# A change to a kernel

A Trainium2 kernel in raw Bass. Each change is traced through the code before it is run; then its result is given, and at the end why.

## The inputs

From the reference program:

~~~python
kernel_name = 'mk_hybrid_d1_jaxref_r8_3f8856'
~~~

The reference program's inputs, by name, type and shape:

~~~text
L0_attn_a_x: float32 [2, 1024, 128]
L0_attn_a_norm_w: float32 [128]
L0_attn_a_in_proj_w: float32 [512, 128]
L0_attn_a_conv_w: float32 [256, 1, 4]
L0_attn_a_conv_b: float32 [256]
L0_attn_a_x_proj_w: float32 [40, 256]
L0_attn_a_dt_proj_w: float32 [256, 8]
L0_attn_a_dt_proj_b: float32 [256]
L0_attn_a_A_log: float32 [256, 16]
L0_attn_a_D: float32 [256]
L0_attn_a_out_proj_w: float32 [128, 256]
L0_attn_b_norm_w: float32 [128]
L0_attn_b_in_proj_w: float32 [772, 128]
L0_attn_b_conv_w: float32 [512, 4]
L0_attn_b_conv_b: float32 [512]
L0_attn_b_dt_bias: float32 [4]
L0_attn_b_A_log: float32 [4]
L0_attn_b_D: float32 [4]
L0_attn_b_ssm_norm_w: float32 [256]
L0_attn_b_out_proj_w: float32 [128, 256]
L0_attn_b_post_norm_w: float32 [128]
L0_attn_b_gate_w: float32 [384, 128]
L0_attn_b_up_w: float32 [384, 128]
L0_attn_b_down_w: float32 [128, 384]
L0_ffn_gate_weight: float32 [8, 128]
L0_ffn_shared_gate_up: float32 [1876, 128]
L0_ffn_shared_down: float32 [128, 938]
L0_ffn_experts_gate_up: float32 [8, 1876, 128]
L0_ffn_experts_down: float32 [8, 128, 938]
~~~

## The kernel

This version passes the check below. Parts that the changes do not touch are left out, as marked.

~~~python
import itertools
from contextlib import ExitStack
import numpy as np
import concourse.bass as bass
from concourse import mybir
F32 = mybir.dt.float32
F32R = mybir.dt.float32r
I32 = mybir.dt.int32
ALU = mybir.AluOpType
ACT = mybir.ActivationFunctionType
AX = mybir.AxisListType
P = 128
BATCH, SEQ = 2, 1024
T = BATCH * SEQ
CH = 512
NCH = T // CH
# ... lines 17 to 30 left out
TOP = 2
TT = T // P
TILES = NI + 1
RING = 3
GATHERS = 8
SLOT_TILES = (TOP * T + EXPERTS * (P - 1)) // P
# ... lines 37 to 56 left out
def cols(c):
    return slice(c * CH, (c + 1) * CH)
def load_stage(k, d):
# ... lines 60 to 64 left out
    k.eye = k.sb("eye", [P, P])
    k.half = k.sb("half", [P, P])
    k.eps = k.sb("eps", [P, 4])
    k.ps = k.ctx.enter_context(nc.psum_tensor("ps", [P, 8, CH], F32))
# ... lines 69 to 87 left out
    with nc.Block() as block:
        @block.sync
        def _(sp):
            for c in range(NCH):
                sp.dma_start(k.x[:, cols(c)], d["xT"][:, cols(c)]).then_inc(k.x_loaded[c], 16)
                if c == 0:
                    sp.dma_start(k.eye[:, :], d["eye"]).then_inc(k.diagonal_loaded, 16)
# ... lines 95 to 138 left out
class Norm:
# ... lines 140 to 146 left out
    CENT, VAR = 4, 0
    def of_tensor(self, pe):
        k, nc = self.k, self.nc
        pe.wait_ge(k.cent_set, 1)
        def variance(c):
            pe.wait_ge(self.squared, c + 1)
            nc.tensor.matmul(k.ps[:, self.VAR + c, :], k.ones[:, :], self.sq_at(c), start=True, stop=True)\
                .then_inc(self.var_ready, 1)
        for c in range(NCH):
            if self.loaded is not None:
                pe.wait_ge(self.loaded[c], 16)
            nc.tensor.matmul(k.ps[:, self.CENT + c, :], k.cent[:, :], k.x[:, cols(c)], start=True, stop=True)\
# ... lines 159 to 162 left out
    def of_scalar(self, act):
        k, nc = self.k, self.nc
        def square(c):
            act.wait_ge(self.centred, c + 1)
            nc.scalar.activation(self.sq_at(c), k.ps[:, self.CENT + c, :], ACT.Square).then_inc(self.squared, 1)
        nc.scalar.preload_act_table_set(LOG_EXP)
        act.wait_ge(k.eps_set, 1)
        def joint(c):
            act.wait_ge(self.var_ready, c + 1)
            nc.scalar.activation(self.joint_at(c), k.ps[:, self.VAR + c, :], ACT.Ln, bias=self.small)\
# ... lines 173 to 175 left out
        def plain(c):
            nc.scalar.activation(self.plain_at(c), k.ps[:, self.VAR + c, :], ACT.Ln, bias=k.eps[:, 0:1])\
# ... lines 178 to 196 left out
    def keep_centred(self, dve, a, b):
        k, nc = self.k, self.nc
        for c in range(a, b):
            dve.wait_ge(self.squared, c + 1)
            nc.vector.tensor_copy(k.xn[:, cols(c)], k.ps[:, self.CENT + c, :]).then_inc(self.kept, 1)
    def scale(self, dve, a, b):
        k, nc = self.k, self.nc
        for c in range(a, b):
            dve.wait_ge(self.joint_ready, c + 1)
            nc.vector.tensor_tensor(self.place(c), k.ps[:, self.CENT + c, :], self.joint_at(c), ALU.mult)\
# ... lines 207 to 214 left out
def mixer_a_stage(k, d):
    nc, ps = k.nc, k.ps
# ... lines 217 to 232 left out
    RING = 4
# ... lines 234 to 278 left out
    with stage, nc.Block() as block:
        @block.sync
        def _(sp):
# ... lines 282 to 288 left out
            sp.dma_start(k.xn_rows[0:1, :], d["eye"][0:1, :]).then_inc(k.first_row, 16)
# ... lines 290 to 313 left out
        def _(pe):
# ... lines 315 to 397 left out
            def accumulate(m):
                g, n = divmod(m, NST)
                for f in range(FT):
# ... lines 401 to 407 left out
                    nc.tensor.matmul(ps[:, Y + f, :], k.eye[:, :], hc[:, s % WAITING, :],
# ... lines 409 to 439 left out
        def _(act):
            def both(v, c):
# ... lines 442 to 452 left out
            def softplus_exp(c):
                act.wait_ge(rest_done, (c + 1) * FT)
                nc.scalar.activation(both(du, c), both(du, c), ACT.Exp, scale=-1.0).then_inc(exp_done, 1)
            def softplus_log(c):
                act.wait_ge(exp_done, c + 1)
                nc.scalar.activation(both(du, c), both(du, c), ACT.Ln, bias=1.0).then_inc(log_done, 1)
# ... lines 459 to 479 left out
            def between(g, s):
# ... lines 481 to 489 left out
                if s == 9:
                    if c < NCH:
                        act.wait_ge(o_read, use(g, TAPS1) + 1)
                        nc.scalar.activation(both(u, c), both(u, c), ACT.Silu).then_inc(u_ready, 1)
# ... lines 494 to 497 left out
                    nc.scalar.activation(both(sz, g), both(sz, g), ACT.Silu).then_inc(z_ready, 1)
# ... lines 499 to 556 left out
        def _(dve):
# ... lines 558 to 567 left out
            def add(g):
                dve.wait_ge(o_ready, use(g + 1, PROJECT) + 1)
                dve.wait_ge(x_folded, g + 1)
                nc.vector.tensor_tensor(k.x[:, cols(g)], k.x[:, cols(g)], ps[:, O, :], ALU.add).then_inc(o_read, 1)
# ... lines 572 to 611 left out
            nc.vector.tensor_tensor(k.cent[:, :], k.eye[:, :], k.ones[:, :], ALU.subtract).then_inc(k.cent_set, 1)
# ... lines 613 to 627 left out
            for f in range(FT):
                nc.vector.tensor_scalar(skip[:, f, :], k.eye[:, :], k.vec[:, VA_D + f:VA_D + f + 1], None, ALU.mult)\
# ... lines 630 to 657 left out
        def _(pool):
            def both(v, c):
# ... lines 660 to 663 left out
            for half in range(2):
                if half:
                    pool.wait_ge(sel_set, 1)
                src = k.eye[32 * half:32 * half + 32, 32 * half:32 * half + NST]
# ... lines 668 to 682 left out
            def half_sequence(g):
                for s in range(STEPS):
# ... lines 685 to 696 left out
                    if g + 1 < NCH:
                        if s == 24:
                            pool.wait_ge(log_done, g + 2)
                            pool.wait_ge(o_read, use(g, DT1) + 1)
                            nc.gpsimd.tensor_tensor(both(delta, g + 1), both(delta, g + 1), both(du, g + 1), ALU.add)\
                                .then_inc(delta_ready, 1)
                        if s == 26:
                            pool.wait_ge(delta_ready, g + 2)
                            nc.gpsimd.tensor_tensor(both(du, g + 1), both(delta, g + 1), both(u, g + 1), ALU.mult)\
# ... lines 706 to 719 left out
def ffn_stage(k, d, which, tag, cleared, ready, out=None, logs=None, following=None):
    nc, ps = k.nc, k.ps
# ... lines 722 to 742 left out
    best, weights, slot_f, tiles_below, lane = [sb(n, [P, TOP, TT]) for n in
                                                "best weights slot_f tiles_below lane".split()]
    weight_hi, weight_lo = [sb(n, [P, TOP, TT], F32R) for n in ("weight_hi", "weight_lo")]
    total, upto, keep, more = [sb(n, [P, EXPERTS, TT]) for n in "total upto keep more".split()]
    tiles, tiles_upto = [sb(n, [P, EXPERTS]) for n in ("tiles", "tiles_upto")]
    past = sb("past", [1, SLOT_TILES, EXPERTS - 1])
    found = sb("found", [1, SLOT_TILES])
    H0 = HALVES[0]
    gates = work[:, 0:2 * H0].rearrange("p (h m) -> p h m", h=2)
    cross = work[:, 2 * H0:2 * H0 + 2 * P].rearrange("p (b m) -> p b m", b=2)
    xt = rounded[:, 2 * H0 + 2 * P:2 * H0 + 6 * P].rearrange("p (v b m) -> p v b m", v=2, b=2)
    tokens = work[:, :].rearrange("p (t m) -> p t m", m=P)
    PAIRS, SLOTS = TOP * TT, SLOT_TILES + 1
    spots = ring[:, RING - 1, 0:3 * PAIRS * SLOTS].rearrange("p (b w j) -> p b w j", b=PAIRS, w=3)
    passed = raw_ring[:, RING - 1, 3 * PAIRS * SLOTS:3 * PAIRS * SLOTS + PAIRS * (SLOTS + 1)]\
        .rearrange("p (b j) -> p b j", b=PAIRS)
    lanes = lane_rows[:, 0:PAIRS, :]
    both = rows[:, 0:PAIRS, :].rearrange("p (a t) m -> p a t m", a=TOP)
    x_loaded = k.gathered
    def gathered(j):
        before = len(range(j % GATHERS, SLOT_TILES, GATHERS))
        return 16 * (j // GATHERS + 1 + which * before)
    w_loaded = sems(" ".join(f"w_loaded{b}" for b in range(RING)))
    out_loaded = sems(" ".join(f"out_loaded{g}" for g in range(NCH)))
    plain_loaded, centred, squared, var_ready, log_done, rstd_ready, normed, x_high, x_low, logits_ready, tokens_turned, \
        tokens_copied, rows_stored, step, exp_ready, chosen_ready, counts_ready, spots_ready, found_ready, \
        source_ready, share_ready, table_ready, w_high, w_ready, g_ready, gu_ready, silu_done, prod_done, high_ready, \
        low_ready, summed, x_added, rest_zero, x_turned, xt_high, xt_low, gates_ready, ups_ready, gates_silu, \
        prods_ready, prods_turned, q_high, q_low, cross_ready, outs_ready, both_ready, tokens_ready, out_added, \
        stored = sems(
            "plain_loaded centred squared var_ready log_done rstd_ready normed x_high x_low logits_ready tokens_turned "
            "tokens_copied rows_stored router_step exp_ready chosen_ready counts_ready spots_ready found_ready "
            "source_ready share_ready table_ready w_high w_ready g_ready gu_ready silu_done prod_done high_ready "
            "low_ready summed x_added rest_zero x_turned xt_high xt_low gates_ready ups_ready gates_silu "
            "prods_ready prods_turned q_high q_low cross_ready outs_ready both_ready tokens_ready out_added "
            "stored")
    if following is not None:
        next_centred, next_squared, next_var, next_loaded, next_log = sems(
            "next_centred next_squared next_var next_loaded next_log")
    sent = k.outputs_sent
    sent_before = 16 * SLOT_TILES * which
# ... lines 784 to 790 stand in the diff
    LAST_ROWS = UT + 2
    PLAIN, COUNT, FIND, SOURCES = 19, 7, 20, 20
    done = 0 if logs is not None else ready
    CENT = (0, 1, 2, 3) if logs is None else (0, 1, 7, 4)
    VAR = (5, 6, 7, 4) if logs is None else (5, 6, 3, 1)
    def pace(q):
        return 0 if q <= 3 else 5 if q < 9 else 1 if q < PLAIN else 3
    plain_dn = prods[:, 1, :].rearrange("p (i m) -> p i m", i=TILES)
    def split(n):
        return max(0, n - PLAIN)
    L = EXPERTS
    N = TT * EXPERTS
    FOUND = 3 * N
    at = L + TT
    thresholds = k.fc[:, L:at]
    numbers = k.fc[0:1, at:at + SLOT_TILES]
    ring_steps = k.fc[0:1, at + SLOT_TILES:at + SLOT_TILES + EXPERTS - 1]
    at += SLOT_TILES + EXPERTS - 1
    edges = k.fc[:, at:at + SLOTS + 1]
    lane_numbers = k.fc[:, at + SLOTS + 1:]
    def sq(c):
        return norm_sq[:, c // 2, (c % 2) * CH:(c % 2 + 1) * CH]
    def rs(c):
        if c < ready:
            return logs[:, c, :]
        return norm_rs[:, c // 2, (c % 2) * CH:(c % 2 + 1) * CH]
    def gate_at(q, m):
        return prods[0:m, 0, (q % 2) * CH:(q % 2 + 1) * CH]
    def up_at(q, m):
        return ps[0:m, UPS[q % 3], :]
    def p_at(half, q, m):
        n = (q if q < NPRE else q + 2) % 4
        return half[0:m, n // 2, (n % 2) * CH:(n % 2 + 1) * CH]
    def k_of(i):
        return P if i < NI else TAIL
    def wide(v):
        return v[:, :].unsqueeze(2).to_broadcast([P, TT, EXPERTS])
    def down_of(ring, place):
        return ring[:, place, 2 * GW:EW].rearrange("p (i h m) -> p i h m", i=TILES, h=2)
    with stage, nc.Block(no_gpsimd_drain=True) as block:
        @block.sync
        def _(sp):
            def load_expert(n):
# ... lines 834 to 852 left out
            for n in range(RING + 1, EXPERTS + 1):
                at = 2 * SLOT_TILES + n - RING
                first = sp.value_load(table[0:1, at:at + 1], min_val=1, max_val=SLOT_TILES)
# ... lines 856 to 858 left out
            for g in range(NCH):
                for a in range(TOP):
                    r = a * T + g * CH
                    sp.dma_start(both[:, a, 4 * g:4 * g + 4, :],
                                 k.token_rows[r:r + CH, :].rearrange("(t p) m -> p t m", p=P))\
                        .then_inc(out_loaded[g], 16)
            if following is not None:
                sp.dma_start(following.w_in[:, :], d["w_inB"]).then_inc(next_loaded, 16)
                sp.dma_start(following.head_rows[:, :, :].rearrange("p a b -> p (a b)"), d["headsB"].partition_broadcast(P))\
                    .then_inc(next_loaded, 16)
                sp.dma_start(following.w_out[:, :, :], d["w_outB"]).then_inc(next_loaded, 16)
                sp.wait_ge(next_loaded, 48)
            if out is not None:
                for g in range(NCH):
                    sp.wait_ge(out_added, g + 1)
# ... lines 874 to 876 left out
        def _(pool):
# ... lines 878 to 922 left out
            for g in range(NCH):
                pool.wait_ge(out_loaded[g], 16 * TOP)
                part = slice(4 * g, 4 * g + 4)
                nc.gpsimd.tensor_tensor(both[:, 0, part, :], both[:, 0, part, :], both[:, 1, part, :], ALU.add)\
                    .then_inc(both_ready, 1)
        @block.tensor
        def _(pe):
            def centre(c):
                nc.tensor.matmul(ps[:, CENT[c], :], k.cent[:, :], k.x[:, cols(c)], start=True, stop=True)\
                    .then_inc(centred, 1)
            def variance(c):
                pe.wait_ge(squared, c - ready + 1)
                nc.tensor.matmul(ps[:, VAR[c], :], k.ones[:, :], sq(c), start=True, stop=True)\
# ... lines 936 to 943 left out
            def turn_tokens(c):
                if c:
                    pe.wait_ge(tokens_copied, c)
                for t in range(4):
                    last = nc.tensor.transpose(ps[:, XT, t * P:(t + 1) * P],
                                               k.xn[:, (4 * c + t) * P:(4 * c + t + 1) * P], k.eye[:, :])
# ... lines 950 to 954 left out
            def gate_up(q):
# ... lines 956 to 958 left out
                if logs is None and q == 1:
                    pe.wait_ge(normed, 1)
                if logs is not None and q == 1:
                    pe.wait_ge(log_done, 2)
                if logs is not None and q == 2:
# ... lines 964 to 983 left out
            def down(q):
# ... lines 985 to 987 left out
                if q == 2 * TILES:
                    pe.wait_ge(x_added, 1)
                if q < PLAIN:
                    pe.wait_ge(prod_done, q + 1)
                    nc.tensor.matmul(ps[:, SUMS[c], :], plain_dn[:, i, :], p_at(norm_sq, q, P),
# ... lines 993 to 995 left out
                product(ps[:, SUMS[c], :], k.sh_dn[:, i, 0, :], k.sh_dn[:, i, 1, :],
# ... lines 997 to 1010 left out
            def turn_products(j):
# ... lines 1012 to 1014 left out
                for i in range(TILES):
                    m = LAST_ROWS if i == NI and j else P
                    last = nc.tensor.transpose(ps[0:m, TR + i // 4, (i % 4) * P:(i % 4 + 1) * P],
                                               prods[:, j % 2, i * P:i * P + m], k.eye[:, :])
# ... lines 1019 to 1024 left out
            def down_tile(j):
# ... lines 1026 to 1029 left out
                for i in range(TILES):
                    a, w = slice(i * P, (i + 1) * P), 2 * GW + 2 * i * P
                    last = nc.tensor.matmul(ps[:, Y2, 0:2 * P], q_hi[:, j % 2, a], in_ring(place, w, w + 2 * P),
                                            start=(i == 0), stop=(i == NI), skip_group_check=True)
                    if i < NI:
                        nc.tensor.matmul(ps[:, Y2, 0:P], q_lo[:, j % 2, a], in_ring(place, w, w + P),
                                         start=False, stop=False, skip_group_check=True)
                last.then_inc(summed, 1)
            def turn_row(j):
# ... lines 1039 to 1041 left out
                if j == 0:
                    pe.wait_ge(x_added, 2)
                if j == 1:
                    pe.wait_ge(x_added, 3)
                nc.tensor.transpose(ps[:, XB if j else XB0, 0:P], rows[:, j, :], k.eye[:, :]).then_inc(x_turned, 1)
# ... lines 1047 to 1071 left out
                    down_tile(j - 2)
                turn_products(j - 1)
                place = expert_of(j)
                for half in range(2):
                    expert_half(j, place, half)
            for c in range(ready, NCH):
                centre(c)
            if logs is None:
                logits_of(0)
                variance(3)
            else:
                logits_of(0)
                variance(2)
                variance(3)
            turn_tokens(0)
            pe.wait_ge(k.shared_ready, 6)
            pe.wait_ge(plain_loaded, 16)
            for q in range(NPRE):
                gate_up(q)
                if q < 3:
                    logits_of(1 + q)
                if 0 < q < NCH:
                    turn_tokens(q)
                if q == COUNT:
                    count()
                if q == FIND:
                    find_tokens()
                if q == NPRE - 1:
                    turn_row(0)
                if q >= 2:
                    down(q - 2)
            down(NPRE - 2)
            first_tile()
            pe.wait_ge(share_ready, 1)
            for j in range(1, SLOT_TILES):
                tile(j)
            down_tile(SLOT_TILES - 2)
            turn_products(SLOT_TILES - 1)
            gate_up(NPRE)
            gate_up(NPRE + 1)
# ... lines 1112 to 1133 stand in the diff
                    nc.tensor.matmul(ps[:, NEXT_CENT[c], :], k.cent[:, :], k.x[:, cols(c)], start=True, stop=True)\
                        .then_inc(next_centred, 1)
                def variance_next(c):
                    pe.wait_ge(next_squared, c + 1)
# ... lines 1138 to 1143 stand in the diff
                variance_next(1)
                centre_next(3)
                variance_next(2)
                variance_next(3)
        @block.scalar
        def _(act):
            def square(c):
                act.wait_ge(centred, c + 1 - ready)
                nc.scalar.activation(sq(c), ps[:, CENT[c], :], ACT.Square).then_inc(squared, 1)
            def log(c):
                act.wait_ge(var_ready, c + 1 - ready)
                nc.scalar.activation(rs(c), ps[:, VAR[c], :], ACT.Ln, bias=k.eps[:, 0:1]).then_inc(log_done, 1)
            def rstd(c):
                if c >= ready:
                    act.wait_ge(log_done, c + 1 - ready)
                nc.scalar.activation(rs(c), rs(c), ACT.Exp, scale=-0.5).then_inc(rstd_ready, 1)
            def split_x(c):
                if c >= done:
                    act.wait_ge(normed, c + 1 - done)
                nc.scalar.activation(x_hi[:, cols(c)], k.xn[:, cols(c)], ACT.Copy).then_inc(x_high, 1)
            def copy_tokens(c):
                act.wait_ge(tokens_turned, c + 1)
                nc.scalar.activation(tokens[:, 4 * c:4 * c + 4, :].rearrange("p t m -> p (t m)"), ps[:, XT, :], ACT.Copy)\
                    .then_inc(tokens_copied, 1)
            def silu(q):
                m = k_of(q % TILES)
                act.wait_ge(g_ready, q + 1)
                if q >= 2:
                    act.wait_ge(prod_done, q - 1)
                nc.scalar.activation(gate_at(q, m), ps[0:m, G + q % 2, :], ACT.Silu).then_inc(silu_done, 1)
            def high(q):
                m = k_of(q % TILES)
                act.wait_ge(prod_done, q + 1)
                if 4 <= q < NPRE:
                    act.wait_ge(summed, q - 3)
                if q >= NPRE:
                    act.wait_ge(summed, SLOT_TILES + max(NPRE, q - 3))
                nc.scalar.activation(p_at(q_hi, q, m), up_at(q, m), ACT.Copy).then_inc(high_ready, 1)
            def evac(j):
                for half in range(2):
# ... lines 1184 to 1206 left out
            if logs is None:
# ... lines 1208 to 1221 left out
            if logs is None:
                copy_tokens(0)
                split_x(1)
            def exponentials():
                act.wait_ge(step, 2)
                nc.scalar.activation(prob[:, :, :], logit[:, :, :], ACT.Exp).then_inc(exp_ready, 1)
            for q in range(NPRE):
                if q == NPRE - 1:
                    high(q - 1)
                silu(q)
                if logs is not None and q == 0:
                    copy_tokens(0)
                    split_x(1)
                if q == 3:
                    exponentials()
                if PLAIN < q < NPRE - 1:
                    high(q - 1)
                if 0 < q < NCH:
                    copy_tokens(q)
                if q in (4, 8):
                    split_x(1 + q // 4)
            act.wait_ge(rows_stored, 16 * TOP * NCH)
            act.wait_ge(share_ready, 1)
            turned(0)
            high(NPRE - 1)
            for j in range(SLOT_TILES):
                tile(j)
            crossed(SLOT_TILES - 2)
            evac(SLOT_TILES - 1)
            silu(NPRE)
            crossed(SLOT_TILES - 1)
            for q in range(NPRE + 1, NQ):
                silu(q)
                high(q - 1)
            high(NQ - 1)
            if following is not None:
                def square_next(c):
                    act.wait_ge(next_centred, c + 1)
                    nc.scalar.activation(work[:, cols(c)], ps[:, NEXT_CENT[c], :], ACT.Square).then_inc(next_squared, 1)
                def log_next(c):
                    act.wait_ge(next_var, c + 1)
                    nc.scalar.activation(following.joint[:, cols(c)], ps[:, NEXT_VAR[c], :], ACT.Ln, bias=k.eps[:, 2:3])\
                        .then_inc(next_log, 1)
# ... lines 1265 to 1272 stand in the diff
                log_next(1)
                rstd_next(0)
                square_next(3)
                log_next(2)
                rstd_next(1)
                log_next(3)
                rstd_next(2)
                rstd_next(3)
        @block.vector
        def _(dve):
            count = [0]
            def then(ins):
                count[0] += 1
                ins.then_inc(step, 1)
            def settled():
                dve.wait_ge(step, count[0])
            def normalise(c):
                dve.wait_ge(rstd_ready, c + 1 - done)
                nc.vector.tensor_tensor(k.xn[:, cols(c)], k.xn[:, cols(c)] if c < ready else ps[:, CENT[c], :], rs(c), ALU.mult).then_inc(normed, 1)
            def x_rest(c):
                dve.wait_ge(x_high, c + 1)
                nc.vector.tensor_tensor(x_lo[:, cols(c)], k.xn[:, cols(c)], x_hi[:, cols(c)].bitcast(F32),
                                        ALU.subtract).then_inc(x_low, 1)
            def softmax():
                dve.wait_ge(logits_ready, NCH)
                logits = ps[:, R, 0:N].rearrange("p (t e) -> p t e", e=EXPERTS)
                then(nc.vector.tensor_reduce(top[:, :], logits, AX.X, ALU.max))
                settled()
                then(nc.vector.tensor_tensor(logit[:, :, :], logits, wide(top), ALU.subtract))
                then(nc.vector.memset(keep[:, :, :], 1.0))
                settled()
                then(nc.vector.memset(keep[:, :, 0:1], 0.0))
                dve.wait_ge(exp_ready, 1)
                then(nc.vector.tensor_reduce(den[:, :], prob[:, :, :], AX.X, ALU.add))
                settled()
                then(nc.vector.reciprocal(den[:, :], den[:, :]))
                settled()
                then(nc.vector.tensor_tensor(prob[:, :, :], prob[:, :, :], wide(den), ALU.mult))
            def choose(left, n):
                settled()
# ... lines 1313 to 1465 left out
                nc.vector.tensor_tensor(share[:, :], share[:, :], LO, ALU.add).then_inc(share_ready, 1)
            def product(q):
                c, i = divmod(q, TILES)
                m = k_of(i)
                dve.wait_ge(silu_done, q + 1)
                if i < NI:
                    dve.wait_ge(gu_ready, c * NI + i + 1)
                    up = up_at(q, m)
                else:
                    up = ps[UT:UT + TAIL, G + q % 2, :]
                if split(q - 2):
                    dve.wait_ge(low_ready, split(q - 2))
                if 4 <= q < PLAIN:
                    dve.wait_ge(summed, q - 3)
                to = p_at(norm_sq, q, m) if q < PLAIN else up_at(q, m)
                nc.vector.tensor_tensor(to, gate_at(q, m), up, ALU.mult).then_inc(prod_done, 1)
            def low(q):
                m = k_of(q % TILES)
                dve.wait_ge(high_ready, split(q + 1))
                nc.vector.tensor_tensor(p_at(q_lo, q, m), up_at(q, m), p_at(q_hi, q, m).bitcast(F32), ALU.subtract)\
                    .then_inc(low_ready, 1)
            def add(c):
                done = (c + 1) * TILES
                dve.wait_ge(summed, done if done <= NPRE else done + SLOT_TILES)
                nc.vector.tensor_tensor(k.x[:, cols(c)], k.x[:, cols(c)], ps[:, SUMS[c], :], ALU.add)\
                    .then_inc(x_added, 1)
            def evac(j):
                for half in range(2):
                    dve.wait_ge(q_high, 2 * j + half + 1)
                    n = CH - half * P
                    a = slice(half * CH, half * CH + n)
                    last = nc.vector.tensor_tensor(q_lo[:, j % 2, a], ps[:, TR + half, 0:n],
                                                   q_hi[:, j % 2, a].bitcast(F32), ALU.subtract)
                    if half:
                        a = slice(NI * P, TILES * P)
                        last = nc.vector.tensor_tensor(q_hi[UT:UT + TAIL, j % 2, a], ps[0:TAIL, TR + 1, n:CH],
                                                       q_hi[0:TAIL, j % 2, a].bitcast(F32), ALU.subtract)
                    last.then_inc(q_low, 1)
            def finish(j):
                dve.wait_ge(cross_ready, j + 1)
# ... lines 1506 to 1511 stand in the diff
                                        xt[:, 0, j % 2, :].bitcast(F32), ALU.subtract).then_inc(xt_low, 1)
            def tile(j):
                if j:
                    turned(j)
                if j >= 2:
                    finish(j - 2)
                if j >= 1:
                    evac(j - 1)
                for half in range(2):
                    if j == 0 and half:
                        add(2)
                    dve.wait_ge(gates_silu, 2 * j + half + 1)
                    dve.wait_ge(ups_ready, 2 * j + half + 1)
                    nc.vector.tensor_tensor(prods[:, j % 2, half * H0:half * H0 + HALVES[half]],
                                            gates[:, half, 0:HALVES[half]], ps[:, 2 * half + 1, 0:HALVES[half]],
                                            ALU.mult).then_inc(prods_ready, 1)
            if logs is None:
                x_rest(0)
                normalise(3)
            else:
                normalise(0)
                normalise(1)
                x_rest(0)
                normalise(2)
                normalise(3)
            routing = itertools.chain(route(), locate(), fill_table())
            for q in range(NPRE):
                if q == NPRE - 1:
                    low(q - 1)
                product(q)
                if PLAIN < q < NPRE - 1:
                    low(q - 1)
                if q == 3:
                    softmax()
                for _ in range(pace(q)):
                    next(routing, None)
                if q in (2, 8, 10):
                    x_rest(1 + q // 5)
                if q == SOURCES:
                    find_sources()
                if q in (11, 19):
                    add(q // 8 - 1)
            turned(0)
            low(NPRE - 1)
            dve.wait_ge(prod_done, NPRE)
            dve.wait_ge(summed, PLAIN)
            nc.vector.memset(prods[:, :, INTER:], 0.0).then_inc(rest_zero, 1)
            for j in range(SLOT_TILES):
                tile(j)
            finish(SLOT_TILES - 2)
            evac(SLOT_TILES - 1)
            product(NPRE)
            finish(SLOT_TILES - 1)
# ... lines 1565 to 1579 stand in the diff
                    nc.vector.tensor_copy(k.xn[:, cols(c)], ps[:, NEXT_CENT[c], :])
                for c in range(NCH):
                    keep_centred(c)
    return counters, spent
class Given:
    def __init__(self, k, ctx):
        sb = lambda name, shape: k.sb("b_" + name, shape, F32, ctx=ctx)
        self.joint = sb("xp", [P, T])
        self.w_in, self.w_out = sb("w_in", [P, 2 * DI + 2 * P + 4]), sb("w_out", [P, FT, P])
        self.head_rows = sb("head_rows", [P, 2, 4])
def mixer_b_stage(k, d, spent, logs, given):
    nc, ps = k.nc, k.ps
    stage = ExitStack()
    sb = lambda name, shape, dt=F32: k.sb("b_" + name, shape, dt, ctx=stage)
    sem = lambda name: k.sem("b_" + name)
    HEADS, HD = 4, 64
    MT = 3
    WC = 3 * MT * P
    PER_SEQ = SEQ // P
    DTW = 2 * DI + 2 * P
    xs = sb("xs", [P, FT, T])
    bc, bc_rounded = k.twin("b_bc", [P, 2, T], stage)
    bT, cT = bc[:, 0, :], bc[:, 1, :]
    sz, x_split = k.twin("b_sz", [P, FT, T], stage)
    y = sb("y", [P, FT, T])
    xp, w_in, head_rows, w_out = given.joint, given.w_in, given.head_rows, given.w_out
    raw_b = sb("raw_b", [P, T])
    shifted = sb("shifted", [P, 2, SEQ])
    dt, dt_log, dta, dt_end, e_end = [sb(n, [P, TT, HEADS]) for n in "dt dt_log dta dt_end e_end".split()]
    dta_hi, dta_lo = [sb(n, [P, TT, HEADS], F32R) for n in ("dta_hi", "dta_lo")]
    neg_a = sb("neg_a", [P, HEADS])
    one, later = [sb(n, [P, P], F32R) for n in ("one", "later")]
    steps_hi, steps_lo = [sb(n, [P, 2, HEADS, P], F32R) for n in ("steps_hi", "steps_lo")]
    toks = sb("toks", [P, 2, 3 * P])
    gram = sb("gram", [P, 2, P])
    mix, c_in = [sb(n, [P, 2, HEADS, P]) for n in ("mix", "c_in")]
    x_dt, x_end, state = [sb(n, [P, 2, HEADS, HD]) for n in ("x_dt", "x_end", "state")]
    kept = sb("kept", [P, HEADS, HD])
    sq = sb("sq", [P, FT, CH])
    rms = sb("rms", [P, NCH, CH])
    w_raw, w_lo = k.twin("b_w_lo", [P, WC], stage)
    w_hi = sb("w_hi", [P, WC], F32R)
    gate = sb("gate", [P, 2, CH])
    var_kept, scaled, plain_log, plain_ready, normed, weighed, out_weighed, masks_set, raw_kept, rot_ready, rot_read, shift_ready, conv_step, pool_conv, \
        silu_done, dt_ready, dt_step, a_ready, dta_ready, ends_ready, ends_done, dt_end_ready, steps_ready, d_ready, \
        e_ready, f_ready, tr_ready, decay_ready, into_ready, toks_ready, gram_ready, mix_ready, c_in_ready, x_dt_ready, \
        x_end_ready, y_summed, ds_ready, kept_ready, state_ready, yd_ready, yz_ready, squared, ms_ready, ms_saved = \
        [sem(n) for n in (
            "var_kept scaled plain_log plain_ready normed weighed out_weighed masks_set raw_kept rot_ready rot_read shift_ready conv_step pool_conv "
            "silu_done dt_ready dt_step a_ready dta_ready ends_ready ends_done dt_end_ready steps_ready d_ready "
            "e_ready f_ready tr_ready decay_ready into_ready toks_ready gram_ready mix_ready c_in_ready x_dt_ready "
            "x_end_ready y_summed ds_ready kept_ready state_ready yd_ready yz_ready squared ms_ready ms_saved").split()]
    raw_ready = [sem(f"raw_ready{i}") for i in range(3)]
    out_ready, log_done, rms_ready, out_scaled, res_done, x_folded, n_squared, n_ready, n_log, n_done, scaled_in, high_x, \
        low_x, mlp_loaded, mlp_weights, g_ready, u_ready, gate_done, prod_done, high_ready, \
        low_ready, tile_summed, x_added, next_ready, next_read = [sem("m_" + n) for n in (
            "out_ready log_done rms_ready out_scaled res_done x_folded n_squared n_ready n_log n_done scaled_in high_x "
            "low_x mlp_loaded mlp_weights g_ready u_ready gate_done prod_done high_ready "
            "low_ready tile_summed x_added next_ready next_read").split()]
    CHANNELS = (3, 0, 1)
    RAW_BANK = (0, 2, 6)
    CENT, VAR = (0, 1, 2, 3), (7, 4, 5, 6)
    ROT = 4
    Y, S, M, D, F, E, TR = 0, 2, 3, 4, 5, 6, 7
    G, O = 4, 0
    U = (6, 7, 3)
    NEXT = 2
    ITEMS = NCH + 1 + NCH * FT
    NQ = NCH * MT
    PIECES = [slice(c * CH, (c + 1) * CH) for c in range(NCH - 1)]
    PIECES += [slice(T - CH, T - CH // 2), slice(T - CH // 2, T)]
    GATED, PAIR = (2, 4, 6, 7, 8), 2
    ALL = len(PIECES)
    def width(p):
        return PIECES[p].stop - PIECES[p].start
    MEAN, OUT = (M, M, M, S, Y), (M, M, M, TR, Y + 1)
    def mean_of(p):
        return ps[:, MEAN[p], 0:width(p)]
    def out_of(p):
        return ps[:, OUT[p], 0:width(p)]
    def y_half(g, f):
        return ps[:, Y + g % 2, f * PAIR * P:(f + 1) * PAIR * P]
    rms_flat = rms[:, :, :].rearrange("p c m -> p (c m)")
    def conv_of(j):
        return xs[:, j, :] if j < 2 else bT if j == 2 else cT
    def tap(j, shift):
        a = VB_TAPS + j * TAPS + TAPS - 1 - shift
        return k.vec[:, a:a + 1]
    def raw_at(i):
        return ps[:, RAW_BANK[i]:RAW_BANK[i] + 2, :].rearrange("p b m -> p (b m)")
    def read_by_act(n):
        return n + 1 if n < NCH else n
    def part_of_x(part, p):
        return x_split[:, part, PIECES[p]]
    def p_at(part, q):
        return bc_rounded[:, part, (q % 4) * CH:(q % 4 + 1) * CH]
    with stage, nc.Block() as block:
        @block.sync
        def _(sp):
            sp.dma_start(w_raw[:, 0:2 * MT * P], d["w_guB"]).then_inc(mlp_loaded, 16)
            sp.dma_start(w_raw[:, 2 * MT * P:], d["w_dnB"]).then_inc(mlp_loaded, 16)
            for used in spent:
                sp.sem_clear(used)
        @block.tensor
        def _(pe):
            def channel(i, b):
# ... lines 1686 to 1734 left out
            def chunk_inputs(c):
                ts = slice(c * P, (c + 1) * P)
# ... lines 1737 to 1748 left out
                nc.tensor.transpose(ps[:, TR, 0:P], xs[:, 0, ts], k.eye[:, :])
                nc.tensor.transpose(ps[:, TR, P:2 * P], xs[:, 1, ts], k.eye[:, :])
                nc.tensor.transpose(ps[:, TR, 2 * P:3 * P], bT[:, ts], k.eye[:, :]).then_inc(tr_ready, 1)
# ... lines 1752 to 1799 left out
            def down(q):
                c, i = divmod(q, MT)
                if i == 0 and c >= 2:
                    pe.wait_ge(x_added, c - 1)
# ... lines 1804 to 1806 left out
            def centre_next(c):
                pe.wait_ge(x_added, c + 1)
# ... lines 1809 to 1871 left out
            for q in range(2, NQ):
# ... lines 1873 to 1882 left out
            down(NQ - 2)
            down(NQ - 1)
        @block.scalar
        def _(act):
# ... lines 1887 to 1901 left out
            def silu_conv(b, i):
                at = slice(b * SEQ, (b + 1) * SEQ)
# ... lines 1904 to 1909 left out
                nc.scalar.activation(conv_of(j)[:, at], conv_of(j)[:, at], ACT.Silu,
# ... lines 1911 to 1957 left out
            def square_next(c):
                act.wait_ge(next_ready, 2 * c + 1)
                act.wait_ge(x_folded, c + 1)
                nc.scalar.activation(k.xn[:, cols(c)], ps[:, NEXT, :], ACT.Copy)
                nc.scalar.activation(y[:, 1, cols(c)], ps[:, NEXT, :], ACT.Square).then_inc(next_read, 1)
# ... lines 1963 to 2027 left out
            for q in range(NQ):
# ... lines 2029 to 2038 left out
                if q in (7, 10):
                    square_next(q // 10)
            high(NQ - 1)
# ... lines 2042 to 2046 left out
        def _(pool):
            def convolve(b):
                at = slice(b * SEQ, (b + 1) * SEQ)
                out = bT[:, at]
# ... lines 2051 to 2099 left out
        def _(dve):
            def convolve(i, b):
                j, at = CHANNELS[i], slice(b * SEQ, (b + 1) * SEQ)
                out, raw = conv_of(j)[:, at], raw_at(i)
# ... lines 2104 to 2131 left out
            def prepare(c):
                ts = slice(c * P, (c + 1) * P)
# ... lines 2134 to 2166 left out
            def gate_y(g):
                at = slice(g * PAIR * P, (g + 1) * PAIR * P)
                dve.wait_ge(y_summed, PAIR * (g + 1))
                for f in range(FT):
                    nc.vector.scalar_tensor_tensor(out=y_half(g, f), in0=xs[:, f, at],
                                                   scalar=k.vec[:, VB_D + f:VB_D + f + 1], in1=y_half(g, f),
                                                   op0=ALU.mult, op1=ALU.add).then_inc(yd_ready, 1)
                if g == 0:
                    dve.wait_ge(rot_read, ITEMS - 1)
                dve.wait_ge(yd_ready, (g + 1) * FT)
                nc.vector.tensor_tensor(y[:, :, at], ps[:, Y + g % 2, :].rearrange("p (f t) -> p f t", f=FT),
                                        sz[:, :, at], ALU.mult).then_inc(yz_ready, 1)
            def residual(p):
                dve.wait_ge(normed, NCH)
                dve.wait_ge(out_ready, p + 1)
                dve.wait_ge(rms_ready, p + 1)
                nc.vector.tensor_tensor(out_of(p), out_of(p), rms_flat[:, PIECES[p]], ALU.mult).then_inc(out_scaled, 1)
                dve.wait_ge(out_scaled, p + 1)
                nc.vector.tensor_tensor(k.xn[:, PIECES[p]], k.xn[:, PIECES[p]], out_of(p), ALU.add).then_inc(res_done, 1)
            def scale_in(p):
                dve.wait_ge(n_done, p + 1)
                nc.vector.tensor_tensor(xp[:, PIECES[p]], k.xn[:, PIECES[p]], raw_b[:, PIECES[p]], ALU.mult)\
                    .then_inc(scaled_in, 1)
            def low_of_x(p):
                dve.wait_ge(high_x, p + 1)
                nc.vector.tensor_tensor(part_of_x(1, p), xp[:, PIECES[p]], part_of_x(0, p).bitcast(F32), ALU.subtract)\
                    .then_inc(low_x, 1)
            def low(q):
                dve.wait_ge(high_ready, q + 1)
                nc.vector.tensor_tensor(p_at(1, q), ps[:, U[q % 3], :], p_at(0, q).bitcast(F32), ALU.subtract)\
                    .then_inc(low_ready, 1)
            def finish(c):
                dve.wait_ge(tile_summed, (c + 1) * MT)
                dve.wait_ge(x_folded, c + 1)
                nc.vector.tensor_tensor(k.x[:, cols(c)], k.x[:, cols(c)], ps[:, O + c % 2, :], ALU.add).then_inc(x_added, 1)
            def keep_variance(c):
                nc.vector.tensor_copy(rms[:, c, :], ps[:, VAR[c], :]).then_inc(var_kept, 1)
            nc.vector.tensor_scalar(w_in[:, :], w_in[:, :], k.vec[:, VB_NORM:VB_NORM + 1], (1.0 + 1e-6) ** -0.5,
                                    ALU.mult, ALU.mult).then_inc(weighed, 1)
            def scale(c):
                nc.vector.tensor_tensor(xp[:, cols(c)], ps[:, CENT[c], :], xp[:, cols(c)], ALU.mult).then_inc(scaled, 1)
            scale(0)
            scale(1)
            keep_variance(1)
            keep_variance(2)
            scale(2)
            scale(3)
            keep_variance(0)
            keep_variance(3)
            convolve(0, 0)
            convolve(1, 0)
            dt_bias()
            convolve(2, 0)
            convolve(0, 1)
            decays()
            convolve(1, 1)
            convolve(2, 1)
            nc.vector.memset(state[:, 0, :, :], 0.0).then_inc(state_ready, 1)
            dve.wait_ge(ends_done, 2)
            nc.vector.tensor_tensor(dt_end[:, :, :].rearrange("p t h -> p (t h)"), dt[:, :, :].rearrange("p t h -> p (t h)"),
                                    ps[:, M, TT * HEADS:2 * TT * HEADS], ALU.mult).then_inc(dt_end_ready, 1)
            dve.wait_ge(dt_end_ready, 1)
            prepare(0)
            for c in range(TT):
                if c + 1 < TT:
                    prepare(c + 1)
                    if c in (6, 10, 14):
                        residual(c // 4 - 1)
                    next_state(c + 1)
                if c in (2, 6, 10):
                    gate_y(c // PAIR - 1)
                if c in (3, 7, 11, 13):
                    gate_y(c // PAIR)
                if c in (8, 12):
                    scale_in(c // 4 - 2)
                if c in (9, 13):
                    low_of_x(c // 4 - 2)
            gate_y(TT // PAIR - 1)
            residual(3)
            residual(4)
            scale_in(2)
            low_of_x(2)
            scale_in(3)
            scale_in(4)
            for q in range(NQ):
                dve.wait_ge(gate_done, q + 1)
                dve.wait_ge(u_ready, q + 1)
                nc.vector.tensor_tensor(ps[:, U[q % 3], :], gate[:, q % 2, :], ps[:, U[q % 3], :], ALU.mult)\
                    .then_inc(prod_done, 1)
                if q:
                    low(q - 1)
                if q in (0, 1):
# ... lines 2259 to 2261 left out
            low(NQ - 1)
            finish(NCH - 1)
def build(nc, d, out):
    ctx = ExitStack()
    with ctx:
# ... lines 2267 to 2272 left out
        f_counters, f_spent = ffn_stage(k, d, 0, "f", a_spent, NCH - 1, following=given)
# ... lines 2274 to 2279 left out
def layout(i):
# ... lines 2281 to 2290 left out
    m = {
        "xT": a("L0_attn_a_x").reshape(T, P).T,
        "vec": np.concatenate(vec, axis=1),
        "eye": np.eye(P, dtype=np.float32),
# ... lines 2295 to 2338 left out
~~~

## The check

Each version is built for the chip and then run in the instruction-level simulator with its race detector on. The run must end, and the outputs must be finite and agree with the reference within bounds. A version can fail by a data race, a semaphore race, a deadlock, NaN or inf, wrong values, a read of memory that it has not written, or a refusal by the build. The simulator fills memory that was never written with NaN and refuses most reads of bytes that still belong to an earlier tile.

## Change 1, to the kernel above

~~~diff
--- before.py
+++ after.py
@@ -784,7 +784,7 @@
     G, R, XT = 0, 6, 5
     UPS = (2, 3, 7)
     SUMS = (4, 5, 4, 4)
-    LAST = (5, 6, 5, 6)
+    LAST = (5, 6, 5)
     XB0, XB, TR, Y2 = 5, 4, 5, 7
     NEXT_CENT, NEXT_VAR = (0, 1, 2, 3), (7, 4, 5, 6)
     NQ = NCH * TILES
@@ -1112,22 +1112,26 @@
             down_tile(SLOT_TILES - 1)
             def turn_rows(g):
                 pe.wait_ge(both_ready, g + 1)
-                if g >= 2:
+                if g == 2:
                     pe.wait_ge(out_added, g - 1)
                 for t in range(4):
-                    last = nc.tensor.transpose(ps[:, LAST[g], t * P:(t + 1) * P], both[:, 0, 4 * g + t, :],
-                                               k.eye[:, :])
+                    at, rows_of = slice(t * P, (t + 1) * P), both[:, 0, 4 * g + t, :]
+                    if g < NCH - 1:
+                        last = nc.tensor.transpose(ps[:, LAST[g], at], rows_of, k.eye[:, :])
+                    else:
+                        last = nc.tensor.matmul(ps[:, SUMS[g], at], rows_of, k.eye[:, :], is_transpose=True,
+                                                start=False, stop=True, skip_group_check=True)
                 last.then_inc(tokens_ready, 1)
             for q in range(NPRE + 2, NQ):
                 gate_up(q)
-                if q == NQ - 1:
-                    turn_rows(0)
+                if q >= NQ - 2:
+                    turn_rows(q - (NQ - 2))
                 down(q - 2)
-            turn_rows(1)
             down(NQ - 2)
+            turn_rows(2)
             down(NQ - 1)
-            turn_rows(2)
-            turn_rows(3)
+            if following is None:
+                turn_rows(3)
             if following is not None:
                 def centre_next(c):
                     pe.wait_ge(out_added, c + 1)
@@ -1138,6 +1142,7 @@
                     nc.tensor.matmul(ps[:, NEXT_VAR[c], :], k.ones[:, :], work[:, cols(c)], start=True, stop=True)\
                         .then_inc(next_var, 1)
                 centre_next(0)
+                turn_rows(3)
                 centre_next(1)
                 variance_next(0)
                 centre_next(2)
@@ -1265,8 +1270,8 @@
                 def rstd_next(c):
                     act.wait_ge(next_log, c + 1)
                     nc.scalar.activation(following.joint[:, cols(c)], following.joint[:, cols(c)], ACT.Exp, scale=-0.5)
+                square_next(0)
                 nc.scalar.preload_act_table_set(LOG_EXP)
-                square_next(0)
                 square_next(1)
                 log_next(0)
                 square_next(2)
@@ -1506,6 +1511,10 @@
                 nc.vector.scalar_tensor_tensor(out=rows[:, j, :], in0=ps[:, Y2, 0:P], scalar=share[:, j:j + 1],
                                                in1=cross[:, j % 2, :], op0=ALU.mult, op1=ALU.add)\
                     .then_inc(outs_ready, 1)
+            def add_rows(g):
+                dve.wait_ge(tokens_ready, g + 1)
+                nc.vector.tensor_tensor(k.x[:, cols(g)], k.x[:, cols(g)], ps[:, LAST[g] if g < NCH - 1 else SUMS[g], :],
+                                        ALU.add).then_inc(out_added, 1)
             def turned(j):
                 dve.wait_ge(xt_high, j + 1)
                 nc.vector.tensor_tensor(xt[:, 1, j % 2, :], ps[:, XB if j else XB0, 0:P],
@@ -1565,15 +1574,11 @@
             for q in range(NPRE + 1, NQ):
                 product(q)
                 low(q - 1)
+                if q == NQ - 2:
+                    add_rows(0)
             low(NQ - 1)
-            for g in range(NCH):
-                if g == 2:
-                    add(NCH - 1)
-                dve.wait_ge(tokens_ready, g + 1)
-                if g == NCH - 1:
-                    dve.wait_ge(x_added, NCH)
-                nc.vector.tensor_tensor(k.x[:, cols(g)], k.x[:, cols(g)], ps[:, LAST[g], :], ALU.add)\
-                    .then_inc(out_added, 1)
+            for g in range(1, NCH):
+                add_rows(g)
             if following is not None:
                 def keep_centred(c):
                     dve.wait_ge(next_squared, c + 1)
~~~

### Trace

1. The hunks in order.
- Bank table: `LAST` drops from four entries to `(5, 6, 5)`.
- Tensor queue, `turn_rows`: the `out_added` wait is kept for g=2 only. For g=3 the target becomes `SUMS[3]` = bank 4, through `matmul(..., is_transpose=True, start=False)`.
- Tensor queue, call order: `turn_rows(0)` and `(1)` go before `down(NQ-4)` and `down(NQ-3)`, and `turn_rows(2)` goes between the last two `down` calls. `turn_rows(3)` comes last if `following is None`, otherwise after `centre_next(0)`.
- Scalar queue: `square_next(0)` moves ahead of the table preload.
- Vector queue: new `add_rows(g)` reads bank 5, 6, 5, 4 and increments `out_added`.
- Vector queue tail: `add_rows(0)` is called at q=NQ-2 and 1 to 3 at the end. `add(NCH-1)` and the wait on `x_added` 4 are gone.

2. Sizes. `NCH` = 2048/512 = 4. `TR + i // 4` with `TR + half` over 512 and 384 columns gives TILES = 7, so NQ = 28. The definition of NPRE is left out. Bank 4 is handed to `XB` after `x_added` 3 and chunk 3 follows the routed tiles, which fits NPRE = 21. The queue tail is then q = 23..27 with `down(21)`..`down(25)`, followed by `down(26)` and `down(27)`.

3. Does the vector queue deadlock with the tensor queue through the early `add_rows(0)`? Vector at q=26 runs `product(26)`, `low(25)`, then waits `tokens_ready` 1. Tensor at q=26 runs `gate_up(26)`, then `turn_rows(0)`, which waits `both_ready` 1. That comes from the pool, after the `out_loaded` DMAs. Those depend on the tile results, the last of which is `finish(SLOT_TILES - 1)`, placed after `product(NPRE)` and before q=22. Nothing in that chain needs `product(27)` or `down(24)`. At q=27 `turn_rows(1)` needs only `both_ready` 2. No cycle appears.

4. Is bank 5 safe for g=2? `turn_rows(2)` waits `out_added` 1, and that increment belongs to `add_rows(0)`, the reader of bank 5. It is issued at q=26 on the vector queue, and `down(26)` ahead of `turn_rows(2)` does not feed it. Closed by `if g == 2: pe.wait_ge(out_added, g - 1)`.

5. Are banks 5 and 6 free for g=0 and 1? They were last the turned products (TR and TR+1), read by scalar and vector `evac`. The waits inside `down_tile` are partly left out. `down_tile` consumes `q_hi` and `q_lo`, both made by `evac`, and `down_tile(SLOT_TILES - 1)` was issued earlier on the tensor queue. The one-step advance of the calls stays after it.

6. Does the transpose with `start=False` add to the chunk-3 sum? `rows_of` is the stationary operand and the identity the moving one, so the product is the transpose, as in `out = in.T @ identity`. The element type is fp32. The Trainium skill's PSUM page says that transposes of 1- or 2-byte elements never accumulate; of fp32 ones it records that they set the written bit. `down(21)`..`down(27)` have written all 512 columns of bank 4 on all partitions, so the bits are set and the flagless write should add. How the simulator treats an fp32 transpose here is not stated outright. The sum `x + (shared + tokens)` replaces two adds, a rounding difference only.

7. Does removing `add(3)` strand a wait? Printed waits on `x_added` are 1 (in `down`), 2 and 3 (in `turn_row`). The wait for `NCH` went with the block. `add(0)`, `add(1)` and `add(2)` still give 3. Nothing printed needs 4.

8. Is `centre_next(0)` allowed to write bank 0 with only `out_added` 1? Bank 0 held the gates for q=26 (`G + q % 2`), read by `silu(26)`. `down(27)` precedes on the tensor queue and consumes the high and low parts of q=27; its wait lines are left out. `low(27)` follows `product(27)`, which waits `silu_done` 28. `add_rows(0)` itself also follows `product(26)`, which waits `silu_done` 27, so bank 0 is free by a printed chain.

9. Banks 1, 2, 3 for `centre_next(1..3)`: bank 1's last readers are `silu(27)` and `product(27)`; bank 2 holds the product of q=27 (`UPS[0]`), read by `high` and `low`; bank 3 belongs to q=25. `centre_next(1)` waits `out_added` 2, and `add_rows(1)` follows `low(27)` on the vector queue. `low(27)` waits `high_ready`. All three are closed by that.

10. Moved `square_next(0)`: it waits `next_centred` 1 and writes `work[:, 0:512]`. That area held gates and cross, whose printed readers (`product` of the tiles and `finish`) come before q=22 on the vector queue. `next_centred` 1 follows `out_added` 1, hence follows them. The move only changes where the table load sits.

11. Next the variance banks: `NEXT_VAR = (7, 4, 5, 6)`. Full tensor order with `following`: `down(27)`, `centre_next(0)`, `turn_rows(3)`, `centre_next(1)`, `variance_next(0)`, `centre_next(2)`, `variance_next(1)`, `centre_next(3)`, `variance_next(2)`, `variance_next(3)`.
- c=0 writes bank 7, product of q=26, finished with `low(26)`, which precedes `out_added` 2. Free.
- c=1 writes bank 4 with `start=True`. Bank 4 now holds the chunk-3 sum plus tokens, and its reader is `add_rows(3)`.

12. Does anything order `add_rows(3)` before `variance_next(1)`? Waits passed by the tensor queue at that point are `out_added` 3 (in `centre_next(2)`) and `next_squared` 2. `out_added` 3 is the increment of `add_rows(2)`, one instruction before `add_rows(3)`. `next_squared` 2 comes from `square_next(1)`, which waits only `next_centred` 2, coming from `centre_next(1)` after `out_added` 2. The scalar queue before it has `square_next(0)`, the preload and nothing that waits on `out_added` 4. `out_added` 4 is first awaited in `centre_next(3)`, after `variance_next(1)` is issued. No chain exists.

13. In the earlier version bank 4 was read by `add(NCH - 1)` ahead of the g=2 add, so `out_added` 3 covered it, and the g=3 tokens sat in bank 6, overwritten only by `variance_next(3)` after `centre_next(3)`. The change moved the last reader of bank 4 one increment later and left the tensor order as it was.

14. Banks 5 and 6: `variance_next(2)` on bank 5 and `variance_next(3)` on bank 6 follow `out_added` 4. Free.

15. Weighing. The tensor write and the vector read of bank 4 touch the same 512 columns on all partitions with no semaphore between them. The PSUM page calls for a guard per bank and quadrant. Timing may often let the read finish first, since `centre_next(2)` runs between, but the detector needs an order. This occurs in the first feed-forward stage, called with `following=given`. The fp32 transpose accumulation is the lesser doubt. Forecast: a data race on bank 4 between `add_rows(3)` and `variance_next(1)`.

Verdict before the run: it fails with a data race (chance of passing: 6 in 100).

### Result

The version failed with a data race.

~~~text
PsumBankConflict: PSUM bank conflict (core 0): PE WRITE(ps) and the earlier DVE READ(ps) both use PSUM bank 4, partitions 0-31, and nothing orders them: the earlier instruction is DVE instruction #619 and engine PE is only synchronized with DVE instructions through #618.
Prior Instruction I-11843 : DVE TensorTensor wait:S[f_tokens_ready]>=4 out=[dt.float32@x_set+1536:[[2048, 128], [1, 512]]] in=[dt.float32@x_set+1536:[[2048, 128], [1, 512]], dt.float32@ps_set+2048:[[4096, 128], [1, 512]]] op=AluOpType.add  update:S[f_out_added]++1
Current Instruction I-10248 :  PE Matmult wait:S[f_next_squared]>=2 out=[dt.float32@ps_set+2048:[[4096, 128], [1, 512]]] in=[dt.float32@f_work_set+512:[[2048, 128], [1, 512]], dt.float32@ones_set:[[128, 128], [1, 128]]] start_tensor_calc=True stop_tensor_calc=True tile_size=(128, 128) tile_position=(0, 0)  update:S[f_next_var]++1
~~~

## Trying a fix

Step 12 found it. DVE #619 is `add_rows(3)`, reading bank 4 once `f_tokens_ready` reaches 4. The Matmult waiting for `f_next_squared` 2 is `variance_next(1)`; PE is synchronized only through #618, `add_rows(2)`. Placing it after `centre_next(3)` supplies `out_added` 4.

~~~diff
--- before.py
+++ after.py
@@ -1147,6 +1147,6 @@
                 variance_next(0)
                 centre_next(2)
+                centre_next(3)
                 variance_next(1)
-                centre_next(3)
                 variance_next(2)
                 variance_next(3)
~~~

`centre_next(3)` waits for `out_added` 4, so the bank 4 read ends before `variance_next(1)` writes. `add_rows(3)` needs only the earlier `turn_rows(3)`, and `log_next(1)` merely waits longer, so no cycle forms. Increments of `next_var` keep their order, and `square_next(3)` still comes after `log_next(1)`. The remaining risk is whether the fp32 transpose with `start=False` adds to the chunk 3 sum; the race stopped the run before the outputs were compared. Chance of passing: 80 in 100.

The patched version passed the check.

The run confirms that placing `variance_next(1)` behind the wait for `out_added` 4 removes the conflict, and that the fp32 transpose with `start=False` gives passing values in the simulator; the patched version was not run on a chip. The patch cures the fault. It gives up only issuing `variance_next(1)` ahead of `centre_next(3)`. A wait for `out_added` 4 in `variance_next`, for c=1, is another place.

## Why change 1 failed

The deciding rule, a semaphore guard per PSUM bank and quadrant, is in the Trainium skill's PSUM page. A chip would be exposed too (not run): overlap raises `PSUM_COLLISION` with wrong reads, and a write that came first would replace the sum.

The trace in hindsight. The forecast was right; steps 11 to 13 decided it, with the reported pair.

Step 2 is false: "TILES = 7, so NQ = 28". Vector `evac` reads tile `NI` at columns 384 to 512 of bank TR+1, so NI = 7, TILES = 8, NQ = 32. `x_added` 3 before `turn_row(1)` then needs NPRE of at least 24, not "NPRE = 21".

The q numbers of steps 3, 4, 6, 8, 9, 10 and 11 inherit this. Step 9's "bank 2 holds the product of q=27" should be q=30; the last, q=31, is in bank 3. Step 11's bank 7 holds q=29. The orderings survive.

Step 10's "gates and cross" is false: H0 exceeds 384, so `cross` starts beyond column 511 and, of the two, only gates lie in columns 0 to 511. Step 13's "left the tensor order as it was" holds only for the `centre_next` and `variance_next` calls among themselves: `turn_rows(3)` now stands between `centre_next(0)` and `centre_next(1)`.

Step 5 leans on left-out waits; step 8 names one too, but closes by a printed chain. The patched version's pass settles step 6's accumulation for the simulator only.

To carry over. When a change moves the last read of a PSUM bank to a later increment, find the next write to that bank and check that the writing queue has already waited for that later count, or that another chain of waits orders the write after the read.
